# A change to a kernel

A Trainium2 kernel in Tile for eight cores. Each change is traced through the code before it is run; then its result is given, and at the end why.

## The inputs

From the reference program:

~~~python
kernel_name = 'mk_seq_postln_d1_jaxref_r8_7f1e28'
_drawn_inputs = setup_float32
def setup_float32(seed: int=0):
    np.random.seed(seed)
    _w = jnp.asarray
    def _L0_attn_setup():
        import jax, jax.numpy as jnp
        import numpy as np
        HIDDEN = 256
        N_HEADS = 16
        HEAD_DIM = HIDDEN // N_HEADS
        def rotate_half(x):
            x1, x2 = jnp.split(x, 2, axis=-1)
            return jnp.concatenate([-x2, x1], axis=-1)
        key = jax.random.key(0)
        k0, k1, k2, k3, k4 = jax.random.split(key, 5)
        B, S = (1, 256)
        scale = 1.0 / np.sqrt(HIDDEN)
        return {'hidden_states': jax.random.normal(k0, (B, S, HIDDEN), dtype=jnp.float32), 'Wq': jax.random.normal(k1, (HIDDEN, HIDDEN), dtype=jnp.float32) * scale, 'Wk': jax.random.normal(k2, (HIDDEN, HIDDEN), dtype=jnp.float32) * scale, 'Wv': jax.random.normal(k3, (HIDDEN, HIDDEN), dtype=jnp.float32) * scale, 'Wo': jax.random.normal(k4, (HIDDEN, HIDDEN), dtype=jnp.float32) * scale, 'gate': jnp.zeros((1, N_HEADS, 1, 1), dtype=jnp.float32)}
    _L0_attn_in = _L0_attn_setup()
    def _L0_ffn_setup():
        import jax, jax.numpy as jnp
        import numpy as np
        B, S, H = (2, 128, 256)
        E, K, F = (8, 2, 176)
        N_SHARED = 2
        FS = F * N_SHARED
        ROUTED_SCALE = 1.0
        def _swiglu_mlp(x, wg, wu, wd):
            return jax.nn.silu(x @ wg.T) * (x @ wu.T) @ wd.T
        key = jax.random.key(0)
        ks = jax.random.split(key, 8)
        def w(k, shape, fan_in):
            return jax.random.normal(k, shape, jnp.float32) * (1.0 / np.sqrt(fan_in))
        return {'hidden_states': jax.random.normal(ks[0], (B, S, H), jnp.float32), 'gate_weight': w(ks[1], (E, H), H), 'w_gate': w(ks[2], (E, F, H), H), 'w_up': w(ks[3], (E, F, H), H), 'w_down': w(ks[4], (E, H, F), F), 'sw_gate': w(ks[5], (FS, H), H), 'sw_up': w(ks[6], (FS, H), H), 'sw_down': w(ks[7], (H, FS), FS)}
    _L0_ffn_in = _L0_ffn_setup()
    _d = {'L0_attn_hidden_states': _L0_attn_in['hidden_states'], 'L0_attn_Wq': _L0_attn_in['Wq'], 'L0_attn_Wk': _L0_attn_in['Wk'], 'L0_attn_Wv': _L0_attn_in['Wv'], 'L0_attn_Wo': _L0_attn_in['Wo'], 'L0_attn_gate': _L0_attn_in['gate'], 'L0_ffn_gate_weight': _L0_ffn_in['gate_weight'], 'L0_ffn_w_gate': _L0_ffn_in['w_gate'], 'L0_ffn_w_up': _L0_ffn_in['w_up'], 'L0_ffn_w_down': _L0_ffn_in['w_down'], 'L0_ffn_sw_gate': _L0_ffn_in['sw_gate'], 'L0_ffn_sw_up': _L0_ffn_in['sw_up'], 'L0_ffn_sw_down': _L0_ffn_in['sw_down']}
    _x0 = _d['L0_attn_hidden_states']
    _d['L0_attn_hidden_states'] = jax.random.normal(jax.random.fold_in(jax.random.key(0), 1), (4, 512, 256), dtype=_x0.dtype)
    del _x0
    return _d
def setup_float32(seed=0):
    import zlib
    import numpy as np
    out = dict(_drawn_inputs(seed))
    spreads = {'L0_attn_gate': (0.0, 0.742)}
    factors = {}
    for name, (base, spread) in spreads.items():
        noise = np.random.default_rng([zlib.crc32(name.encode()), seed]).standard_normal(out[name].shape)
        drawn = base * np.exp(spread * noise) if base else spread * noise
        out[name] = jnp.asarray(drawn.astype(out[name].dtype))
    for name, factor in factors.items():
        out[name] = (out[name] * factor).astype(out[name].dtype)
    return out
def setup_inputs():
    return {k: jnp.asarray(v).astype(jnp.bfloat16) for k, v in setup_float32(0).items()}
~~~

## The kernel

This version passes the check below.

~~~python
import numpy as np
import ml_dtypes
from concourse import bass, mybir
from concourse.libnrt import PhysicalAddress
from concourse.replica_groups import get_dma_mask_from_physical, logical_to_physical_core_id
BF = mybir.dt.bfloat16
F32 = mybir.dt.float32
AF = mybir.ActivationFunctionType
OP = mybir.AluOpType
ET = mybir.EngineType
NH, HD, H = 16, 16, 256
E, F, FS = 8, 176, 352
NT = 14
LIM = 70.0
def input_shard_spec():
    return {"L0_attn_hidden_states": (("core_a", "core_b"), None, None)}
def _bf(a):
    return np.ascontiguousarray(np.asarray(a, np.float32).astype(ml_dtypes.bfloat16))
def _constants():
    inv = 1.0 / 10000.0 ** (np.arange(0, H, 2, dtype=np.float32) / np.float32(H))
    fr = np.arange(512, dtype=np.float32)[None, :] * inv[:, None]
    cos, sin = np.cos(fr), np.sin(fr)
    rope = np.stack([cos, sin], 1)
    rope = np.concatenate([rope, rope[:, :, :256]], 2)
    sel = np.zeros((16, 11, 128), np.float32)
    for j in range(11):
        for p in range(128):
            sel[(128 * j + p) // F, j, p] = 1.0
    return _bf(rope), _bf(sel.reshape(16, -1))
def kernel(tc, ins, outs):
    nc = tc.nc
    x = ins["L0_attn_hidden_states"]
    out = outs[0]
    rope_np, sel_np = _constants()
    rope_d = nc.inline_tensor(rope_np, name="rope_tab")
    sel_d = nc.inline_tensor(sel_np, name="sel_tab")
    PE, ACT, DVE = ET.PE, ET.Activation, ET.DVE
    U32 = mybir.dt.uint32
    with (
        tc.sbuf_pool(name="sb", bufs=1) as sb,
        tc.sbuf_pool(name="wk", bufs=2) as wk,
        tc.psum_pool(name="ps", bufs=2) as ps,
    ):
        def big(name, shape, dt=F32):
            return ps.tile(shape, dt, name=name, tag="s", bufs=2)
        def side_bank(name, shape, dt=F32):
            return ps.tile(shape, dt, name=name, tag="c", bufs=2)
        def acc_bank(name, shape, dt=F32):
            return ps.tile(shape, dt, name=name, tag="pv", bufs=1)
        def y_bank(name, shape, dt=F32):
            return ps.tile(shape, dt, name=name, tag="y", bufs=1)
        T = {}
        for name, shape in (
            ("xT", [128, 2, 512]), ("xo", [128, 2, H]), ("rope", [128, 2, 512]), ("ident", [128, 128]),
            ("hmask", [128, 8, 128]), ("warm", [128, 256]), ("hm", [128, 8]), ("gt", [128, NH]), ("gwn", [8, H]),
            ("sel", [128, 11 * 128]), ("swdn", [128, 2, 384]), ("wdn", [128, 2, E, F]),
            ("va", [128, 4, NH, HD + 2]), ("cwp", [128, 2, 128]),
            ("wTg", [128, 2, E * F]), ("wTu", [128, 2, E * F]), ("wTsg", [128, 2, 384]), ("wTsu", [128, 2, 384]),
            ("nWq", [128, 2, H]), ("nWk", [128, 2, H]), ("nWv", [128, 2, H]), ("nWo", [128, 2, H]),
            ("tWq", [128, 2, H]), ("tWk", [128, 2, H]), ("tWv", [128, 2, H]),
            ("q_r", [128, 2, 256]), ("k_r", [128, 2, 512]), ("kf", [128, 2, 512]), ("qf", [128, 2, 256]),
            ("mblk", [128, 2, 144]), ("woT", [128, 2, H]), ("gwT", [128, 2, 8]), ("wdT", [128, NT, H]),
            ("kft", [128, 4, 2, 128]), ("t1", [128, 2, NH, HD]), ("x1", [128, 2, H]), ("yo", [128, 2, H]),
            ("x1T", [128, 2, 2, 128]), ("cwT", [128, 2, 128]), ("recv", [128, 2, 8, H]),
        ):
            T[name] = sb.tile(shape, BF, name=name)
        xT, xo, rope, ident, hmask, warm, hm = (T[k] for k in ("xT", "xo", "rope", "ident", "hmask", "warm", "hm"))
        q_r, k_r, va, kf, qf, mblk = (T[k] for k in ("q_r", "k_r", "va", "kf", "qf", "mblk"))
        woT, gwT, wdT, t1, x1, yo, x1T, cwT, recv, sel, cwp = (
            T[k] for k in ("woT", "gwT", "wdT", "t1", "x1", "yo", "x1T", "cwT", "recv", "sel", "cwp")
        )
        scr = sb.tile([128, 1], F32, name="scr")
        cst = sb.tile([128, 8], F32, name="cst")
        gg = sb.tile([128, 2, NH], F32, name="gg")
        ggr = sb.tile([128, NH], F32, name="ggr")
        def halves(a):
            return a.rearrange("(q p) c -> p q c", p=128)
        wd_flat = T["wdn"][:].rearrange("p c e f -> p c (e f)")
        pvs = {}
        V = {}
        qh = {}
        raws = {}
        def start():
            nc.vector.memset(warm[:].bitcast(U32), 0)
            nc.vector.memset(hm[:], 1.0)
            nc.vector.memset(ident[:], 1.0)
            nc.scalar.dma_start(out=T["nWq"][:], in_=halves(ins["L0_attn_Wq"]))
            nc.scalar.dma_start(out=T["nWk"][:], in_=halves(ins["L0_attn_Wk"]))
            nc.scalar.activation(scr[:], warm[:, 0:1], AF.Exp)
            nc.gpsimd.affine_select(
                out=ident[:], in_=ident[:], pattern=[[-1, 128]], base=0, channel_multiplier=1,
                compare_op=OP.is_equal, fill=0.0,
            )
            nc.gpsimd.affine_select(
                out=hm[:], in_=hm[:], pattern=[[-HD, 8]], base=0, channel_multiplier=1, compare_op=OP.is_ge, fill=0.0
            )
            nc.gpsimd.affine_select(
                out=hm[:], in_=hm[:], pattern=[[HD, 8]], base=HD - 1, channel_multiplier=-1, compare_op=OP.is_ge, fill=0.0
            )
            for arm in tc.SwitchCoreId([ET.SP], n=128):
                o = (arm.logical % 2) * 256
                nc.sync.dma_start_transpose(out=xT[:, :, 0:256], in_=x[0, o : o + 256, :])
                nc.sync.dma_start(out=rope[:], in_=rope_d[:, :, o : o + 512])
                nc.sync.dma_start_transpose(out=xT[:, :, 256:512], in_=x[0, 256 - o : 512 - o, :])
                nc.sync.dma_start(out=xo[:], in_=halves(x[0, o : o + 256, :]))
            nc.gpsimd.dma_start(out=T["nWv"][:], in_=halves(ins["L0_attn_Wv"]))
            nc.gpsimd.dma_start(
                out=T["gt"][:], in_=ins["L0_attn_gate"].rearrange("a h b c -> (a b c) h").to_broadcast([128, NH])
            )
            nc.gpsimd.dma_start(out=T["gwn"][:], in_=ins["L0_ffn_gate_weight"][:, :])
            nc.gpsimd.dma_start(out=T["nWo"][:], in_=halves(ins["L0_attn_Wo"]))
            nc.vector.memset(sel[:].bitcast(U32), 0)
            nc.vector.memset(T["swdn"][:, :, FS:], 0.0)
            for k in ("wTsg", "wTsu"):
                nc.vector.memset(T[k][:, :, FS:], 0.0)
            nc.vector.memset(va[:, :, :, HD + 1 : HD + 2], 1.0)
            nc.vector.memset(cst[:, 0:1], -0.5)
            nc.vector.memset(cst[:, 1:2], 1e-5)
            nc.vector.memset(cwp[:], 0.0)
            nc.vector.tensor_copy(hmask[:], hm[:].unsqueeze(2).to_broadcast([128, 8, 128]))
            nc.gpsimd.dma_start(out=sel[0:16, :], in_=sel_d[:, :])
            nc.gpsimd.dma_start(out=T["swdn"][:, :, 0:FS], in_=halves(ins["L0_ffn_sw_down"]))
            for hc in range(2):
                nc.sync.dma_start(
                    out=T["wdn"][:, hc],
                    in_=ins["L0_ffn_w_down"][:, hc * 128 : (hc + 1) * 128, :].rearrange("e p f -> p e f"),
                )
            nc.sync.dma_start_transpose(out=T["wTg"][:], in_=ins["L0_ffn_w_gate"].rearrange("e f h -> (e f) h"))
            nc.sync.dma_start_transpose(out=T["wTu"][:], in_=ins["L0_ffn_w_up"].rearrange("e f h -> (e f) h"))
            nc.sync.dma_start_transpose(out=T["wTsg"][:, :, 0:FS], in_=ins["L0_ffn_sw_gate"][:, :])
            nc.sync.dma_start_transpose(out=T["wTsu"][:, :, 0:FS], in_=ins["L0_ffn_sw_up"][:, :])
            for hc in range(2):
                nc.sync.dma_start_transpose(out=wdT[:, 0:11, hc * 128 : (hc + 1) * 128], in_=wd_flat[:, hc, :])
                nc.sync.dma_start_transpose(out=wdT[:, 11:14, hc * 128 : (hc + 1) * 128], in_=T["swdn"][:, hc, :])
            pwm = y_bank("pwm", [128, 256])
            for _ in range(10):
                nc.tensor.matmul(pwm[:], lhsT=warm[:, 0:128], rhs=warm[:], start=True, stop=True)
        def wtrans(k, eng, alloc):
            p = alloc("pw", [128, 2, H], BF)
            for oc in range(2):
                for hc in range(2):
                    nc.tensor.transpose(
                        p[:, hc, oc * 128 : (oc + 1) * 128], T["n" + k][:, oc, hc * 128 : (hc + 1) * 128], ident[:]
                    )
            eng(T["t" + k][:], p[:])
        def proj(wname, tok0, alloc):
            p = alloc("pq", [128, 2, 256])
            for dc in range(2):
                for hc in range(2):
                    nc.tensor.matmul(
                        p[:, dc, :], lhsT=T["t" + wname][:, hc, dc * 128 : (dc + 1) * 128],
                        rhs=xT[:, hc, tok0 : tok0 + 256], start=(hc == 0), stop=(hc == 1),
                    )
            raw = sb.tile([128, 2, 256], BF, name="raw%s%d" % (wname, tok0))
            nc.scalar.copy(raw[:], p[:])
            raws[wname, tok0] = raw
        def rot(wname, tok0, dst, dst0, dc):
            raw = raws[wname, tok0]
            a = wk.tile([128, 256], BF, name="ra")
            b = wk.tile([128, 256], BF, name="rb")
            nc.vector.tensor_tensor(out=a[:], in0=raw[:, dc, :], in1=rope[:, 0, tok0 : tok0 + 256], op=OP.mult)
            nc.vector.tensor_tensor(out=b[:], in0=raw[:, 1 - dc, :], in1=rope[:, 1, tok0 : tok0 + 256], op=OP.mult)
            nc.vector.tensor_tensor(
                out=dst[:, dc, dst0 : dst0 + 256], in0=a[:], in1=b[:], op=OP.add if dc else OP.subtract
            )
        def mask_q(qt, dc, h0=0, h1=8):
            if (qt, dc) not in qh:
                qh[qt, dc] = sb.tile([128, 8, 128], BF, name="qh%d%d" % (qt, dc))
            nc.vector.tensor_tensor(
                out=qh[qt, dc][:, h0:h1, :],
                in0=q_r[:, dc, qt * 128 : (qt + 1) * 128].unsqueeze(1).to_broadcast([128, h1 - h0, 128]),
                in1=hmask[:, h0:h1, :], op=OP.mult,
            )
        def values(t2, alloc):
            p = alloc("pv_", [128, 2, H])
            for i in range(2):
                tt = t2 * 2 + i
                for hc in range(2):
                    nc.tensor.matmul(
                        p[:, i, :], lhsT=xT[:, hc, tt * 128 : (tt + 1) * 128], rhs=T["tWv"][:, hc, :],
                        start=(hc == 0), stop=(hc == 1),
                    )
            nc.scalar.copy(va[:, t2 * 2 : t2 * 2 + 2, :, 0:HD], p[:].rearrange("p t (h d) -> p t h d", h=NH))
        sc, ex_ = {}, {}
        def scores(u):
            qt, j = divmod(u, 8)
            dc, h0 = j // 4, 2 * (j % 4)
            s = big("s", [128, 4, 2, 128])
            for kt in range(4):
                nc.tensor.matmul(
                    s[:, kt], lhsT=k_r[:, dc, kt * 128 : (kt + 1) * 128], rhs=qh[qt, dc][:, h0 : h0 + 2, :],
                    start=True, stop=True,
                )
            sc[u] = s
        def exps(u):
            e = wk.tile([128, 4, 2, 128], BF, name="e", bufs=4)
            nc.scalar.activation(e[:], sc.pop(u)[:], AF.Exp, scale=0.25)
            ex_[u] = e
        def pv_unit(u):
            qt, j = divmod(u, 8)
            e = ex_.pop(u)
            if qt not in pvs:
                pvs[qt] = (y_bank if qt else acc_bank)("pv%d" % qt, [128, NH, HD + 1])
            for hh in range(2):
                h = 2 * j + hh
                for kt in range(4):
                    nc.tensor.matmul(
                        pvs[qt][:, h, :], lhsT=e[:, kt, hh, :], rhs=va[:, kt, h, 0 : HD + 1], start=(kt == 0), stop=(kt == 3)
                    )
        def check_sq():
            V["sq"] = {}
            for src, n in ((q_r, 256), (k_r, 512)):
                V["sq"][n] = sb.tile([128, 2, n], BF, name="sq%d" % n)
                nc.gpsimd.tensor_tensor(out=V["sq"][n][:], in0=src[:], in1=src[:], op=OP.mult)
        def check_norm():
            pn = side_bank("pn", [128, 6, 2, 8])
            for n, t0, nt in ((256, 0, 2), (512, 2, 4)):
                for t in range(nt):
                    for dc in range(2):
                        nc.tensor.matmul(
                            pn[:, t0 + t, dc, :], lhsT=V["sq"][n][:, dc, t * 128 : (t + 1) * 128], rhs=hm[:],
                            start=True, stop=True,
                        )
            V["nmax"] = sb.tile([128, 2], BF, name="nmax")
            for i, a in enumerate((pn[:, 0:2], pn[:, 2:6])):
                nc.vector.tensor_reduce(
                    V["nmax"][:, i : i + 1], a.rearrange("p t c h -> p (t c h)"), axis=mybir.AxisListType.X, op=OP.max
                )
        def check_flag():
            pf = side_bank("pf", [1, 2, 128])
            for i in range(2):
                nc.tensor.matmul(pf[:, i, :], lhsT=V["nmax"][:, i : i + 1], rhs=ident[:], start=True, stop=True)
            top = sb.tile([1, 2], F32, name="ntop")
            flag = sb.tile([1, 1], mybir.dt.int32, name="flag")
            nc.vector.tensor_reduce(top[:], pf[:], axis=mybir.AxisListType.X, op=OP.max)
            nc.vector.tensor_scalar(
                out=flag[:], in0=top[:, 0:1], scalar1=top[:, 1:2], scalar2=16.0 * LIM * LIM, op0=OP.mult, op1=OP.is_gt
            )
            V["flag"] = flag
        def exact_softmax(qt):
            if "reg" not in V:
                V["reg"] = nc.values_load(V["flag"][:], engines=(PE, ACT, DVE), min_val=0, max_val=1)
            with tc.If(V["reg"] != 0):
                mx = wk.tile([128, NH], BF, name="fmx")
                for h in range(NH):
                    s = side_bank("fs", [128, 512])
                    nc.tensor.matmul(
                        s[:], lhsT=qh[qt, h // 8][:, h % 8, :], rhs=k_r[:, h // 8, :], start=True, stop=True
                    )
                    nc.vector.tensor_reduce(mx[:, h : h + 1], s[:], axis=mybir.AxisListType.X, op=OP.max)
                pm = side_bank("fpm", [NH, 128], BF)
                nc.tensor.transpose(pm[:], mx[:], ident[:])
                neg = wk.tile([NH, 128], BF, name="fneg")
                nc.vector.memset(neg[:], -1.0)
                mb = wk.tile([NH, NH, 128], BF, name="fmb")
                nc.vector.tensor_tensor(
                    out=mb[:], in0=pm[:].unsqueeze(1).to_broadcast([NH, NH, 128]),
                    in1=ident[0:NH, 0:NH].unsqueeze(2).to_broadcast([NH, NH, 128]), op=OP.mult,
                )
                for h0 in range(0, NH, 4):
                    dc, hh = h0 // 8, h0 % 8
                    po = side_bank("fpo", [4 * (HD + 2), 512])
                    for kt in range(4):
                        s = side_bank("fs", [128, 512])
                        nc.tensor.matmul(
                            s[:], lhsT=k_r[:, dc, kt * 128 : (kt + 1) * 128], rhs=qh[qt, dc][:, hh : hh + 4, :],
                            start=True, stop=False,
                        )
                        nc.tensor.matmul(s[:], lhsT=neg[:], rhs=mb[:, h0 : h0 + 4, :], start=False, stop=True)
                        e = wk.tile([128, 512], BF, name="fe")
                        nc.scalar.activation(e[:], s[:], AF.Exp, scale=0.25)
                        nc.tensor.matmul(
                            po[:], lhsT=va[:, kt, h0 : h0 + 4, :].rearrange("p h e -> p (h e)"), rhs=e[:],
                            start=(kt == 0), stop=(kt == 3),
                        )
                    oT = wk.tile([4 * (HD + 2), 4, 128], BF, name="foT")
                    nc.vector.tensor_copy(oT[:].rearrange("p h t -> p (h t)"), po[:])
                    pt = side_bank("fpt", [128, 4, 90], BF)
                    ptf = pt[:].rearrange("p h e -> p (h e)")
                    for h in range(4):
                        nc.tensor.transpose(ptf[:, h * 72 : (h + 1) * 72], oT[:, h, :], ident[0:72, 0:72])
                    ra = wk.tile([128, 4], F32, name="fra")
                    nc.vector.reciprocal(ra[:], pt[:, :, HD])
                    nc.vector.tensor_tensor(
                        out=V["t2", qt][:, h0 : h0 + 4, :], in0=pt[:, :, 0:HD],
                        in1=ra[:].unsqueeze(2).to_broadcast([128, 4, HD]), op=OP.mult,
                    )
        fx = {}
        def feats_exp(n):
            fx[n] = sb.tile([128, 2, n], BF, name="fx%d" % n)
            nc.scalar.activation(fx[n][:], (k_r if n == 512 else q_r)[:], AF.Exp)
        def feats_relu():
            for src, n in ((k_r, 512), (q_r, 256)):
                fx["r", n] = sb.tile([128, 2, n], BF, name="rl%d" % n)
                nc.vector.tensor_scalar(out=fx["r", n][:], in0=src[:], scalar1=0.0, scalar2=None, op0=OP.max)
        def feats(n):
            nc.vector.tensor_scalar(out=fx[n][:], in0=fx[n][:], scalar1=1.0, scalar2=None, op0=OP.min)
            nc.vector.tensor_tensor(out=(kf if n == 512 else qf)[:], in0=fx[n][:], in1=fx["r", n][:], op=OP.add)
        def memory_t(t0):
            pt = side_bank("pkf", [128, 2, 2, 128], BF)
            for i in range(2):
                for dc in range(2):
                    nc.tensor.transpose(pt[:, i, dc, :], kf[:, dc, (t0 + i) * 128 : (t0 + i + 1) * 128], ident[:])
            nc.vector.tensor_copy(T["kft"][:, t0 : t0 + 2], pt[:])
        def memory():
            pm = side_bank("pm", [128, 2, 144])
            for dc in range(2):
                for tt in range(4):
                    nc.tensor.matmul(
                        pm[:, dc, :], lhsT=T["kft"][:, tt, dc, :],
                        rhs=va[:, tt, dc * 8 : dc * 8 + 8, :].rearrange("p h e -> p (h e)"),
                        start=(tt == 0), stop=(tt == 3),
                    )
            nc.vector.tensor_tensor(
                out=mblk[:].rearrange("p c (h e) -> p c h e", h=8),
                in0=pm[:].rearrange("p c (h e) -> p c h e", h=8),
                in1=hmask[:, :, 0 : HD + 2].unsqueeze(1).to_broadcast([128, 2, 8, HD + 2]), op=OP.mult,
            )
        def gates_exp():
            nc.scalar.activation(gg[:, 0, :], T["gt"][:], AF.Exp, scale=-1.0)
            nc.scalar.activation(gg[:, 1, :], T["gt"][:], AF.Exp, scale=1.0)
        def gates():
            nc.vector.tensor_scalar(
                out=va[:, :, :, HD], in0=gg[:, 1, :].unsqueeze(1).to_broadcast([128, 4, NH]), scalar1=1.0, scalar2=None,
                op0=OP.add,
            )
            nc.vector.tensor_scalar(out=gg[:, 0, :], in0=gg[:, 0, :], scalar1=1.0, scalar2=None, op0=OP.add)
            nc.vector.reciprocal(ggr[:], gg[:, 0, :])
        def prep_wo():
            p = side_bank("pwo", [128, 2, H + 8], BF)
            for oc in range(2):
                for hc in range(2):
                    nc.tensor.transpose(
                        p[:, hc, oc * 128 : (oc + 1) * 128], T["nWo"][:, oc, hc * 128 : (hc + 1) * 128], ident[:]
                    )
            for hc in range(2):
                nc.tensor.transpose(p[:, hc, H : H + 8], T["gwn"][:, hc * 128 : (hc + 1) * 128], ident[0:8, 0:8])
            nc.vector.tensor_copy(woT[:], p[:, :, 0:H])
            nc.vector.tensor_copy(gwT[:], p[:, :, H : H + 8])
        def lin(qt):
            pm = side_bank("pmo", [128, NH, HD + 2])
            for dc in range(2):
                nc.tensor.matmul(
                    pm[:, dc * 8 : dc * 8 + 8, :].rearrange("p h e -> p (h e)"),
                    lhsT=qf[:, dc, qt * 128 : (qt + 1) * 128], rhs=mblk[:, dc, :], start=True, stop=True,
                )
            ra = wk.tile([128, NH], F32, name="ra0")
            nc.vector.reciprocal(ra[:], pm[:, :, HD + 1])
            nc.vector.tensor_tensor(out=ra[:], in0=ra[:], in1=ggr[:], op=OP.mult)
            nc.vector.tensor_tensor(
                out=t1[:, qt], in0=pm[:, :, 0:HD], in1=ra[:].unsqueeze(2).to_broadcast([128, NH, HD]), op=OP.mult
            )
        def attn_a(qt, h0=0, h1=NH):
            pv = pvs[qt]
            if ("t2", qt) not in V:
                V["t2", qt] = wk.tile([128, NH, HD], BF, name="t2")
            ra = wk.tile([128, NH], F32, name="ra1", bufs=3)
            nc.vector.reciprocal(ra[:, h0:h1], pv[:, h0:h1, HD])
            nc.vector.tensor_tensor(
                out=V["t2", qt][:, h0:h1, :], in0=pv[:, h0:h1, 0:HD],
                in1=ra[:, h0:h1].unsqueeze(2).to_broadcast([128, h1 - h0, HD]), op=OP.mult,
            )
        def attn_s(qt):
            V["pct", qt] = acc_bank("pct", [128, 2, 128])
            for dc in range(2):
                nc.tensor.matmul(
                    V["pct", qt][:, dc, :], lhsT=t1[:, qt, dc * 8 : dc * 8 + 8, :], rhs=ident[:],
                    start=(dc == 0), stop=False,
                )
        def attn_b(qt):
            cT = wk.tile([128, 2, 128], BF, name="cT")
            for dc in range(2):
                nc.tensor.matmul(
                    V["pct", qt][:, dc, :], lhsT=V["t2", qt][:, dc * 8 : dc * 8 + 8, :], rhs=ident[:],
                    start=False, stop=(dc == 1),
                )
            nc.vector.tensor_copy(cT[:], V["pct", qt][:])
            V["cT", qt] = cT
        def ln_a(key, r):
            st = wk.tile([128, 6], F32, name="st")
            mv = wk.tile([128, 2], F32, name="mv")
            nc.vector.bn_stats(st[:], r)
            nc.vector.bn_aggr(mv[:], st[:])
            rs = wk.tile([128, 1], F32, name="rs")
            nc.gpsimd.tensor_tensor(out=rs[:], in0=mv[:, 1:2], in1=cst[:, 1:2], op=OP.add)
            nc.gpsimd.tensor_tensor(out=rs[:], in0=rs[:], in1=cst[:, 0:1], op=OP.pow)
            V[key] = (r, mv, rs)
        def ln_b(key, dst):
            r, mv, rs = V[key]
            nc.vector.tensor_scalar(out=dst, in0=r, scalar1=mv[:, 0:1], scalar2=rs[:], op0=OP.subtract, op1=OP.mult)
        def attn_c(qt):
            po = side_bank("po", [128, H])
            nc.tensor.matmul(po[:], lhsT=ident[:], rhs=xo[:, qt, :], start=True, stop=False)
            for dc in range(2):
                nc.tensor.matmul(po[:], lhsT=V["cT", qt][:, dc, :], rhs=woT[:, dc, :], start=False, stop=(dc == 1))
            ln_a(("l1", qt), po[:])
        def attn_d(qt):
            ln_b(("l1", qt), x1[:, qt, :])
        def router_a(qt):
            pt = side_bank("pxt", [128, 2, 128], BF)
            for hc in range(2):
                nc.tensor.transpose(pt[:, hc, :], x1[:, qt, hc * 128 : (hc + 1) * 128], ident[:])
            nc.vector.tensor_copy(x1T[:, qt], pt[:])
        def router_b(qt):
            pr = side_bank("pr", [128, 8])
            for hc in range(2):
                nc.tensor.matmul(pr[:], lhsT=x1T[:, qt, hc, :], rhs=gwT[:, hc, :], start=(hc == 0), stop=(hc == 1))
            t = {k: wk.tile([128, n], F32, name="rt_" + k) for k, n in
                 (("top", 8), ("th", 8), ("dn", 8), ("ex", 8), ("sel2", 8), ("zs", 1), ("nm", 1), ("den", 1))}
            t["lg"] = pr
            nc.vector.max(out=t["top"][:], in_=pr[:])
            nc.vector.tensor_scalar(out=t["nm"][:], in0=t["top"][:, 0:1], scalar1=-0.5, scalar2=None, op0=OP.mult)
            V["rt", qt] = t
        def router_exp(qt):
            t = V["rt", qt]
            nc.scalar.activation(t["th"][:], t["lg"][:], AF.Tanh, bias=t["nm"][:], scale=0.5)
        def router_w(qt):
            t = V["rt", qt]
            nc.vector.tensor_scalar(out=t["dn"][:], in0=t["th"][:], scalar1=-1.0, scalar2=1.0, op0=OP.mult, op1=OP.add)
            nc.vector.reciprocal(t["dn"][:], t["dn"][:])
            nc.vector.scalar_tensor_tensor(
                out=t["ex"][:], in0=t["th"][:], scalar=1.0, in1=t["dn"][:], op0=OP.add, op1=OP.mult,
                accum_out=t["zs"][:],
            )
            nc.vector.scalar_tensor_tensor(
                out=t["sel2"][:], in0=t["lg"][:], scalar=t["top"][:, 1:2], in1=t["ex"][:], op0=OP.is_ge, op1=OP.mult,
                accum_out=t["den"][:],
            )
            den = t["den"]
            nc.vector.scalar_tensor_tensor(out=den[:], in0=t["zs"][:], scalar=1e-20, in1=den[:], op0=OP.mult, op1=OP.add)
            nc.vector.reciprocal(den[:], den[:])
            nc.vector.tensor_scalar(out=cwp[:, qt, 0:8], in0=t["sel2"][:], scalar1=den[:], scalar2=None, op0=OP.mult)
        def router_t(qt):
            pc = side_bank("pcw", [128, 128], BF)
            nc.tensor.transpose(pc[:], cwp[:, qt, :], ident[:])
            nc.vector.tensor_copy(cwT[:, qt], pc[:])
        m = {}
        def units(u0):
            return min(4, NT - u0)
        def gate_up(qt, u0, part=None):
            n = units(u0)
            if ("p", qt, u0) not in m:
                m["p", qt, u0] = big("pgu", [128, 2, 4, 128])
            p = m["p", qt, u0]
            for ki, k in enumerate(("g", "u")):
                if part is not None and ki != part:
                    continue
                for i in range(n):
                    j = u0 + i
                    for hc in range(2):
                        lw = (
                            T["wT" + k][:, hc, j * 128 : (j + 1) * 128] if j < 11
                            else T["wTs" + k][:, hc, (j - 11) * 128 : (j - 10) * 128]
                        )
                        nc.tensor.matmul(p[:, ki, i, :], lhsT=lw, rhs=x1T[:, qt, hc, :], start=(hc == 0), stop=(hc == 1))
        def act_unit(qt, u0):
            n, p = units(u0), m["p", qt, u0]
            a = wk.tile([128, 4, 128], BF, name="ma", bufs=3)
            nc.scalar.activation(a[:, 0:n], p[:, 0, 0:n], AF.Silu)
            u = wk.tile([128, 4, 128], BF, name="mu", bufs=3)
            nc.scalar.copy(u[:, 0:n], p[:, 1, 0:n])
            m["au", qt, u0] = (a, u)
        def glu(qt, u0, eng=nc.vector):
            n, (a, u) = units(u0), m["au", qt, u0]
            b = wk.tile([128, 4, 128], BF, name="mb", bufs=4)
            eng.tensor_tensor(out=b[:, 0:n], in0=a[:, 0:n], in1=u[:, 0:n], op=OP.mult)
            m["b", qt, u0] = b
        def weight_b(qt, u0):
            pb = acc_bank("pb", [128, 4, 128])
            for i in range(min(4, 11 - u0)):
                nc.tensor.matmul(
                    pb[:, i, :], lhsT=sel[:, (u0 + i) * 128 : (u0 + i + 1) * 128], rhs=cwT[:, qt], start=True, stop=True
                )
            m["pb", qt, u0] = pb
        def weigh(qt, u0):
            n = min(4, 11 - u0)
            hT = wk.tile([128, 4, 128], BF, name="mh", bufs=3)
            nc.vector.tensor_tensor(
                out=hT[:, 0:n], in0=m["b", qt, u0][:, 0:n], in1=m["pb", qt, u0][:, 0:n], op=OP.mult
            )
            m["h", qt, u0] = hT
        def down(qt, u0, last=False):
            if ("py", qt) not in V:
                V["py", qt] = (side_bank if qt else y_bank)("py", [128, H])[:]
            py = V["py", qt]
            if u0 == 12:
                nc.tensor.matmul(py, lhsT=ident[:], rhs=x1[:, qt, :], start=True, stop=False)
            for i in range(units(u0)):
                j = u0 + i
                src = m["h" if j < 11 else "b", qt, u0]
                nc.tensor.matmul(py, lhsT=src[:, i, :], rhs=wdT[:, j, :], start=False, stop=(last and i == units(u0) - 1))
        with tc.manual_schedule(engines={ACT}):
            with tc.manual_schedule(engines={PE, DVE}):
                start()
                wtrans("Wq", nc.scalar.copy, big)
                wtrans("Wk", nc.vector.tensor_copy, big)
                proj("Wq", 0, side_bank)
                proj("Wk", 0, side_bank)
                wtrans("Wv", nc.scalar.copy, acc_bank)
                proj("Wk", 256, big)
                rot("Wq", 0, q_r, 0, 0)
                mask_q(0, 0, 0, 4)
                rot("Wk", 0, k_r, 0, 0)
                rot("Wk", 256, k_r, 256, 0)
                values(0, side_bank)
                values(1, side_bank)
                scores(0)
                gates_exp()
                gates()
                mask_q(0, 0, 4, 8)
                rot("Wq", 0, q_r, 0, 1)
                rot("Wk", 0, k_r, 0, 1)
                rot("Wk", 256, k_r, 256, 1)
                mask_q(0, 1)
                side = {
                    1: lambda: (prep_wo(), check_sq(), feats_relu()),
                    2: lambda: (feats_exp(512), feats(512)),
                    3: lambda: (check_norm(), memory_t(0)),
                    4: lambda: (memory_t(2), feats_exp(256), check_flag()),
                    5: lambda: (feats(256), mask_q(1, 0), memory()),
                    6: lambda: lin(0),
                    7: lambda: lin(1),
                    8: lambda: (attn_a(0), exact_softmax(0)),
                    9: lambda: (attn_s(0), attn_b(0), mask_q(1, 1)),
                    10: lambda: attn_c(0),
                    11: lambda: attn_d(0),
                    12: lambda: router_a(0),
                    13: lambda: (router_b(0), router_exp(0)),
                    14: lambda: gate_up(0, 12),
                    15: lambda: (attn_a(1, 0, 14), router_w(0)),
                }
                for g in range(16):
                    exps(g)
                    if g == 8:
                        pv_unit(7)
                    if g + 1 < 16:
                        scores(g + 1)
                    if g and g != 8:
                        pv_unit(g - 1)
                    if g in side:
                        side[g]()
                    if g == 8:
                        nc.vector.tensor_copy(recv[0:1, 0, 0, 0:1], mblk[0:1, 0, 0:1])
                attn_s(1)
                pv_unit(15)
                attn_a(1, 14, 16)
                exact_softmax(1)
                gate_up(0, 0)
                attn_b(1)
                router_t(0)
                act_unit(0, 12)
                glu(0, 12, nc.gpsimd)
                act_unit(0, 0)
                attn_c(1)
                gate_up(0, 4, 0)
                weight_b(0, 0)
                glu(0, 0)
                weigh(0, 0)
                gate_up(0, 4, 1)
                act_unit(0, 4)
                down(0, 12)
                attn_d(1)
                gate_up(0, 8)
                act_unit(0, 8)
                router_a(1)
                glu(0, 4)
                weight_b(0, 4)
                router_b(1)
                router_exp(1)
                weigh(0, 4)
                gate_up(1, 12)
                act_unit(1, 12)
                glu(1, 12, nc.gpsimd)
                down(0, 0)
                weight_b(0, 8)
                gate_up(1, 0)
                act_unit(1, 0)
                router_w(1)
                glu(0, 8)
                weigh(0, 8)
                down(0, 4)
                router_t(1)
                gate_up(1, 4)
                act_unit(1, 4)
                glu(1, 0)
                down(0, 8, True)
                weight_b(1, 0)
                weigh(1, 0)
                down(1, 12)
                gate_up(1, 8)
                act_unit(1, 8)
                glu(1, 4)
                weight_b(1, 4)
                weigh(1, 4)
                down(1, 0)
                ln_a(("l2", 0), V["py", 0])
                weight_b(1, 8)
                glu(1, 8)
                weigh(1, 8)
                down(1, 4)
                ln_b(("l2", 0), yo[:, 0, :])
                down(1, 8, True)
            outr = out[:, :, :].flatten_outer_dims().rearrange("(r q p) c -> q p r c", r=8, q=2)
            with tc.collective(replica_groups=[list(range(8))], shared_outs=[recv[:]], sems=2) as cc:
                for qt in range(2):
                    if qt == 1:
                        ln_a(("l2", 1), V["py", 1])
                        ln_b(("l2", 1), yo[:, 1, :])
                    nc.scalar.dma_start(out=outr[qt, :, 0, :], in_=yo[:, qt, :])
                    for arm in tc.SwitchCoreId([ET.Pool, ET.SP], n=256):
                        node = arm.pa.node_id
                        rank = arm.logical % 8
                        first = arm.logical - rank
                        phys = [logical_to_physical_core_id(first + r, node, trn_type="TRN2") for r in range(8)]
                        if rank:
                            pa = PhysicalAddress.from_phys(phys[0])
                            cc.remote_dma(
                                recv[:, qt, rank, :], yo[:, qt, :], remote_sem=cc.sems[qt], pid=pa.pnc, routing_id=pa.rid,
                                dma_engine_mask=get_dma_mask_from_physical(phys[rank], phys[0]),
                            )
                        else:
                            if qt == 0:
                                cc.wait_entry_barrier(synchronizes=[recv[:]])
                            n = sum(get_dma_mask_from_physical(p, phys[0]).bit_count() for p in phys[1:])
                            cc.wait_inc(cc.sems[qt], n, acquire=[recv[:, qt]])
                            nc.sync.dma_start(out=outr[qt, :, 1:8, :], in_=recv[:, qt, 1:8, :])
~~~

## The check

Each version is built for the chip and then run in the instruction-level simulator with its race detector on. The run must end, and the outputs must be finite and agree with the reference within bounds. A version can fail by a data race, a semaphore race, a deadlock, NaN or inf, wrong values, a read of memory that it has not written, or a refusal by the build. The simulator fills memory that was never written with NaN and refuses most reads of bytes that still belong to an earlier tile. Tile gives a tile its slot at its first write; tiles of one tag take their slots in the order in which the code first writes them, while other ready work may be reordered; a deadlock over slots is found when the kernel is built.

## Change 1, to the kernel above

~~~diff
--- before.py
+++ after.py
@@ -163,10 +163,10 @@
             nc.vector.tensor_tensor(
                 out=dst[:, dc, dst0 : dst0 + 256], in0=a[:], in1=b[:], op=OP.add if dc else OP.subtract
             )
-        def mask_q(qt, dc, h0=0, h1=8):
+        def mask_q(qt, dc, h0=0, h1=8, eng=nc.vector):
             if (qt, dc) not in qh:
                 qh[qt, dc] = sb.tile([128, 8, 128], BF, name="qh%d%d" % (qt, dc))
-            nc.vector.tensor_tensor(
+            eng.tensor_tensor(
                 out=qh[qt, dc][:, h0:h1, :],
                 in0=q_r[:, dc, qt * 128 : (qt + 1) * 128].unsqueeze(1).to_broadcast([128, h1 - h0, 128]),
                 in1=hmask[:, h0:h1, :], op=OP.mult,
@@ -289,10 +289,11 @@
         def feats_exp(n):
             fx[n] = sb.tile([128, 2, n], BF, name="fx%d" % n)
             nc.scalar.activation(fx[n][:], (k_r if n == 512 else q_r)[:], AF.Exp)
-        def feats_relu():
-            for src, n in ((k_r, 512), (q_r, 256)):
-                fx["r", n] = sb.tile([128, 2, n], BF, name="rl%d" % n)
-                nc.vector.tensor_scalar(out=fx["r", n][:], in0=src[:], scalar1=0.0, scalar2=None, op0=OP.max)
+        def feats_relu(n):
+            fx["r", n] = sb.tile([128, 2, n], BF, name="rl%d" % n)
+            nc.vector.tensor_scalar(
+                out=fx["r", n][:], in0=(k_r if n == 512 else q_r)[:], scalar1=0.0, scalar2=None, op0=OP.max
+            )
         def feats(n):
             nc.vector.tensor_scalar(out=fx[n][:], in0=fx[n][:], scalar1=1.0, scalar2=None, op0=OP.min)
             nc.vector.tensor_tensor(out=(kf if n == 512 else qf)[:], in0=fx[n][:], in1=fx["r", n][:], op=OP.add)
@@ -335,8 +336,10 @@
                     )
             for hc in range(2):
                 nc.tensor.transpose(p[:, hc, H : H + 8], T["gwn"][:, hc * 128 : (hc + 1) * 128], ident[0:8, 0:8])
-            nc.vector.tensor_copy(woT[:], p[:, :, 0:H])
-            nc.vector.tensor_copy(gwT[:], p[:, :, H : H + 8])
+            V["pwo"] = p
+        def copy_wo():
+            nc.vector.tensor_copy(woT[:], V["pwo"][:, :, 0:H])
+            nc.vector.tensor_copy(gwT[:], V["pwo"][:, :, H : H + 8])
         def lin(qt):
             pm = side_bank("pmo", [128, NH, HD + 2])
             for dc in range(2):
@@ -422,12 +425,17 @@
                 out=t["ex"][:], in0=t["th"][:], scalar=1.0, in1=t["dn"][:], op0=OP.add, op1=OP.mult,
                 accum_out=t["zs"][:],
             )
+        def router_v(qt):
+            t = V["rt", qt]
             nc.vector.scalar_tensor_tensor(
                 out=t["sel2"][:], in0=t["lg"][:], scalar=t["top"][:, 1:2], in1=t["ex"][:], op0=OP.is_ge, op1=OP.mult,
                 accum_out=t["den"][:],
             )
             den = t["den"]
             nc.vector.scalar_tensor_tensor(out=den[:], in0=t["zs"][:], scalar=1e-20, in1=den[:], op0=OP.mult, op1=OP.add)
+        def router_u(qt):
+            t = V["rt", qt]
+            den = t["den"]
             nc.vector.reciprocal(den[:], den[:])
             nc.vector.tensor_scalar(out=cwp[:, qt, 0:8], in0=t["sel2"][:], scalar1=den[:], scalar2=None, op0=OP.mult)
         def router_t(qt):
@@ -513,21 +521,21 @@
                 rot("Wk", 256, k_r, 256, 1)
                 mask_q(0, 1)
                 side = {
-                    1: lambda: (prep_wo(), check_sq(), feats_relu()),
-                    2: lambda: (feats_exp(512), feats(512)),
-                    3: lambda: (check_norm(), memory_t(0)),
-                    4: lambda: (memory_t(2), feats_exp(256), check_flag()),
-                    5: lambda: (feats(256), mask_q(1, 0), memory()),
-                    6: lambda: lin(0),
-                    7: lambda: lin(1),
+                    1: lambda: (prep_wo(), check_sq()),
+                    2: lambda: (feats_relu(512), feats_exp(512), feats(512), copy_wo()),
+                    3: lambda: (mask_q(1, 0, eng=nc.gpsimd), mask_q(1, 1, eng=nc.gpsimd), feats_relu(256)),
+                    4: lambda: (memory_t(0), check_norm(), feats_exp(256)),
+                    5: lambda: (memory_t(2), check_flag(), feats(256)),
+                    6: memory,
+                    7: lambda: lin(0),
                     8: lambda: (attn_a(0), exact_softmax(0)),
-                    9: lambda: (attn_s(0), attn_b(0), mask_q(1, 1)),
-                    10: lambda: attn_c(0),
+                    9: lambda: (attn_s(0), attn_b(0)),
+                    10: lambda: (attn_c(0), lin(1)),
                     11: lambda: attn_d(0),
                     12: lambda: router_a(0),
-                    13: lambda: (router_b(0), router_exp(0)),
-                    14: lambda: gate_up(0, 12),
-                    15: lambda: (attn_a(1, 0, 14), router_w(0)),
+                    13: lambda: router_b(0),
+                    14: lambda: router_exp(0),
+                    15: lambda: (attn_a(1, 0, 14), gate_up(0, 12), router_w(0)),
                 }
                 for g in range(16):
                     exps(g)
@@ -546,13 +554,15 @@
                 attn_a(1, 14, 16)
                 exact_softmax(1)
                 gate_up(0, 0)
+                router_v(0)
                 attn_b(1)
-                router_t(0)
+                router_u(0)
                 act_unit(0, 12)
                 glu(0, 12, nc.gpsimd)
                 act_unit(0, 0)
+                gate_up(0, 4, 0)
                 attn_c(1)
-                gate_up(0, 4, 0)
+                router_t(0)
                 weight_b(0, 0)
                 glu(0, 0)
                 weigh(0, 0)
@@ -562,38 +572,40 @@
                 attn_d(1)
                 gate_up(0, 8)
                 act_unit(0, 8)
+                weight_b(0, 4)
                 router_a(1)
                 glu(0, 4)
-                weight_b(0, 4)
                 router_b(1)
                 router_exp(1)
                 weigh(0, 4)
                 gate_up(1, 12)
                 act_unit(1, 12)
                 glu(1, 12, nc.gpsimd)
-                down(0, 0)
                 weight_b(0, 8)
                 gate_up(1, 0)
                 act_unit(1, 0)
+                down(0, 0)
                 router_w(1)
+                router_v(1)
                 glu(0, 8)
+                router_u(1)
                 weigh(0, 8)
                 down(0, 4)
-                router_t(1)
                 gate_up(1, 4)
                 act_unit(1, 4)
+                router_t(1)
                 glu(1, 0)
                 down(0, 8, True)
+                gate_up(1, 8)
+                act_unit(1, 8)
                 weight_b(1, 0)
                 weigh(1, 0)
                 down(1, 12)
-                gate_up(1, 8)
-                act_unit(1, 8)
                 glu(1, 4)
                 weight_b(1, 4)
+                ln_a(("l2", 0), V["py", 0])
                 weigh(1, 4)
                 down(1, 0)
-                ln_a(("l2", 0), V["py", 0])
                 weight_b(1, 8)
                 glu(1, 8)
                 weigh(1, 8)
~~~

### Trace

1. The diff, hunk by hunk.
- `mask_q` gains `eng`; it touches `qh`, `q_r`, `hmask`.
- `feats_relu(n)` now makes one `fx["r", n]` per call.
- `prep_wo` stores `V["pwo"]`; `copy_wo` reads it (PSUM tag "c", 2 slots).
- `router_w` is cut in three. `router_v` holds the `sel2` line, which reads `t["lg"]` (tile `pr`, tag "c"), and the `den` line. `router_u` holds the reciprocal and the `cwp` write.
- The `side` table: masks for qt=1 go to GpSimd in trip 3; memory, check and lin steps move later; `lin(1)` goes to trip 10, `router_exp(0)` to 14, `gate_up(0, 12)` and `router_w(0)` to 15.
- Tail: `router_v(0)` after `gate_up(0, 0)`, `router_u(0)` after `attn_b(1)`, `gate_up(0, 4, 0)` before `attn_c(1)`, `router_t(0)` after it.
- Second tail hunk: `weight_b`, `down`, `router_t(1)`, `gate_up(1, 8)` and `ln_a(("l2", 0), ...)` move (tags "s", "pv", "y", "c", and the wk tags).

2. `mask_q` on GpSimd. Operands are `q_r`, `hmask` and `qh`, all bf16 SBUF tiles. The Trainium skill's PSUM page bars GpSimd from PSUM only, and none of these is in PSUM. `q_r` is written in both `dc` halves by `rot("Wq", 0, q_r, 0, 0)` and the later `dc=1` call, before the loop. The first reader of `qh[1,0]` is `scores(8)`, issued in trip 7; the masks are written in trip 3 and Tile carries the dependence across engines. Closed.

3. Feature names. `fx["r",512]` and `fx[512]` are made in trip 2 before `feats(512)`. `fx["r",256]` comes in trip 3, `fx[256]` in 4, `feats(256)` in 5. `kf` precedes `memory_t(0)` in 4 and `memory_t(2)` in 5; `memory` in 6 then has all four `kft` tiles. `lin(0)` in 7 follows `mblk` and `qf`. `t1[:,1]` comes in trip 10 and is read by `attn_s(1)` after the loop. `recv[0:1, 0, 0, 0:1]` reads `mblk` in trip 8, after trip 6. All written first.

4. Tag "c", trips 1 to 7. `pwo` is written in trip 1 and read by `copy_wo` in trip 2; no other "c" tile is created in between (`check_sq` and the features use SBUF). Trip 4: `pkf`, then `pn`. Trip 5: `pkf`, `pf`; each is read within its own step. `V["flag"]` is set in trip 5, before `exact_softmax(0)` in trip 8. `lin(0)`'s `pmo` is finished in trip 7, so the If of trip 8 begins with both slots reclaimable. No fault here.

5. Tag "c", trips 10 to 14. `attn_c(0)` writes `po`, which is held until `ln_b` in `attn_d(0)`, trip 11, because `V[key] = (r, mv, rs)` keeps it. `lin(1)` puts `pmo` in the other slot and finishes with it. Trip 12: `pxt`, read at once. Trip 13: `router_b(0)` writes `pr` and sets `t["lg"] = pr`. Trip 14: `router_exp(0)` reads it. Trip 15: `router_w(0)` now stops at `ex` and does not read `pr`.

6. When is `pr` released? Its last reader is now `in0=t["lg"][:], scalar=t["top"][:, 1:2]` in `router_v(0)`. The code order after the loop is `attn_s(1)`, `pv_unit(15)`, `attn_a(1, 14, 16)`, `exact_softmax(1)`, `gate_up(0, 0)`, `router_v(0)`. So `pr` occupies one of the two "c" slots through the whole of `exact_softmax(1)`. Does that If manage with a single slot?

7. The If body with one free slot. First loop, h=0: `fs` is written by PE, reduced by DVE, released; h=1 takes the same slot, and so on to h=15. `fpm` takes it next and is released after the `mb` multiply. Only the overlap is lost up to here.

8. Second loop, h0=0. kt=0: `s = side_bank("fs", ...)` takes the free slot, the `Exp` into `e` is its last reader, and it is released. Then `nc.tensor.matmul(po[:], ..., start=(kt == 0), ...)` first writes `po`, which takes that slot. `po` must live through kt=3 and the copy into `oT`. kt=1: a new `fs` needs a slot. Slot one holds `pr`, slot two holds `po`. `po` is released only after kt=1..3, each of which needs its own `fs`. `pr` is released only after `router_v(0)`.

9. Can `router_v(0)` run before the If? Its data are ready: `ex` comes from trip 15. But the code is under `tc.manual_schedule(engines={PE, DVE})`, so the DVE instructions keep the written order, and `router_v(0)` stands after the DVE work of the If. An If is also scheduled as one unit, with nothing from outside interleaved. The cycle is: `fs` at kt=1 waits for `pr`'s slot, `pr` waits for `router_v(0)`, and `router_v(0)` waits for the end of the If, which contains that `fs`. It does not depend on the flag's value, since slots are assigned while building.

10. Was this cycle absent before? `router_w(0)` with the `sel2` line stood in trip 15, ahead of `exact_softmax(1)`, so `pr` was already dead and `po` and `fs` had both slots. The difference lies exactly in the moved line.

11. Remaining tail, tag "s". `pgu(0,12)` follows s14, read in trip 14; `pgu(0,0)` follows s15; `pgu(0,4)` takes `pgu(0,12)`'s slot, whose reader `act_unit(0, 12)` stands earlier. `gate_up(1, 8)` takes `pgu(1,0)`'s slot after `act_unit(1, 0)`. No cycle.

12. Remaining tail, tag "pv" (1 slot): `pct` is read in `attn_b(1)` before `weight_b(0, 0)`; `weight_b(0, 4)` follows `weigh(0, 0)`; `weight_b(0, 8)` follows `weigh(0, 4)`; `weight_b(1, 0)` follows `weigh(0, 8)`. Tag "mb" (4): `b(1,8)` needs a slot, and the reader of `b(1,12)`, `down(1, 12)`, comes earlier. Tag "mh" (3): `h(1,0)` needs `h(0,0)`, read by `down(0, 0)` earlier. `ln_a(("l2", 0), ...)` follows `down(0, 8, True)`, so it reads a finished sum.

13. `router_t(0)` follows `router_u(0)`, so `cwp[:,0]` is written. At that point `po` of `attn_c(1)` holds one "c" slot and `pcw` takes the other, released by `cwT`. `router_v(1)` and `router_u(1)` precede `router_t(1)`. These close.

14. Weighing. The moved steps and new operands hold up, except the split that carries `pr` across `exact_softmax(1)`. That If needs two "c" slots at once, for `po` and `fs`, and has only one. The wait is certain on every schedule that keeps the written DVE order, and the build should find it before any value is computed. The forecast is a slot deadlock at the build.

Verdict before the run: it deadlocks (chance of passing: 4 in 100).

### Result

The version deadlocked.

~~~text
concourse.bass_interp.DeadlockException: Deadlock detected!
Tile fs_1404 (needed by I-1402, BassTileConditionalBlock from kernel.py::243) is waiting for a slot of tag 'c' of pool 'ps' (bufs=2); only 1 of that tag's slots is held (by pr_1333), but this control-flow block can't start until as many are free as its body uses.
If the tiles on a line above must be live at the same time, raise bufs= for their tag or give some of them another tag.
Core 0, ins I-1599, InstMatmult from kernel.py::463 deadlocked waiting for instruction I-1402, BassTileConditionalBlock from kernel.py::243 to start in instruction I-1599
Core 0, ins I-1600, InstMatmult from kernel.py::463 deadlocked waiting for instruction I-1599, InstMatmult from kernel.py::463 to start in instruction I-1600
Core 0, ins I-1601, InstMatmult from kernel.py::463 deadlocked waiting for instruction I-1600, InstMatmult from kernel.py::463 to start in instruction I-1601
Core 0, ins I-1604, InstMatmult from kernel.py::463 deadlocked waiting for instruction I-1602, InstMatmult from /op
~~~

## Trying a fix

Steps 6 to 9 found this fault: pr_1333 is the `pr` of `router_b(0)`, and fs_1404 belongs to block I-1402, `exact_softmax(1)`. The block needs both tag 'c' slots, so the reads in `router_v(0)` must precede it; `router_u(0)` may stay later.

~~~diff
--- before.py
+++ after.py
@@ -553,7 +553,7 @@
                 pv_unit(15)
                 attn_a(1, 14, 16)
+                router_v(0)
                 exact_softmax(1)
                 gate_up(0, 0)
-                router_v(0)
                 attn_b(1)
                 router_u(0)
~~~

`router_v(0)` needs only `ex`, `zs`, `top` and `pr`, all written by trip 15, so it can end before the If and leave both tag 'c' slots free. `sel2` and `den` then wait in SBUF for `router_u(0)`, with two buffers per tag and one later user. The remaining risk is a hidden fault in the reordered tail; counting its 's', 'pv', 'y', 'c', 'ma', 'mb' and 'mh' tiles shows no cycle. Chance of passing: 92 in 100.

The patched version passed the check.

The pass confirms that finishing the reads of `pr` before `exact_softmax(1)` removes the cycle, and that the count showing no cycle in the tail holds; the patched version was not run on a chip. The patch cures the fault. It gives up the place of `router_v(0)` behind the If and keeps the split. Returning only the `sel2` line to `router_w(0)` is another place to mend, not run.

## Why change 1 failed

The deciding rule comes from the message: a control-flow block whose tiles of a tag are all first written inside it cannot start until as many slots of that tag are free as its body uses. The body of `exact_softmax(qt)` uses both slots of tag "c", for `po` and `fs`, whatever the flag will be.

Before the change, the `sel2` line ran in `router_w(0)` in trip 15. That last read of `pr` stood ahead of the If in the written DVE order, so both slots could be free when the block started.

On a chip. The build stops while the instructions are being ordered, so no program exists and nothing reaches a chip.

The trace in hindsight. The forecast was right, by the true cause. Step 6 and the part of step 9 on the written DVE order decided it: `pr` holds a "c" slot until `router_v(0)`, and `router_v(0)` stands behind the If.

Steps 7 to 9 are false where they let the body begin: "Only the overlap is lost up to here" and the `fs` "at kt=1" as the waiting tile. By the message the block "can't start until as many are free as its body uses", so nothing inside it runs with one slot. The cycle of step 9 has the same two ends, but closes at the start of the If.

The failing run settles the doubt in step 6 and does not test steps 11 to 13; the patched version, which keeps those moves, passed. The trace named no second fault. Step 1 is also wrong to list `router_w(0)` among the calls that go to trip 15: it already stood there, as step 10 says, and only its split is new.

To carry over. When a tile is written before a control-flow block whose body does not use it, and the schedule keeps its last read behind the block, count the slots of that tile's tag that the block's body uses; if the body's tiles of that tag are all first written inside it, by this message as many must be free before the block starts, besides the slot that the tile holds.
